# A change to a kernel

A Trainium2 kernel in raw Bass. Each change is traced through the code before it is run; then its result is given, and at the end why.

## The inputs

From the reference program:

~~~python
kernel_name = 'mk_seq_preln_d2_jaxref_r8_4417a1'
~~~

The reference program's inputs, by name, type and shape:

~~~text
L0_attn_x: float32 [2, 1024, 128]
L0_attn_ln1_g: float32 [2, 128]
L0_attn_ln1_b: float32 [2, 128]
L0_attn_ln2_g: float32 [2, 128]
L0_attn_ln2_b: float32 [2, 128]
L0_attn_wq: float32 [2, 128, 128]
L0_attn_bq: float32 [2, 128]
L0_attn_wk: float32 [2, 128, 128]
L0_attn_bk: float32 [2, 128]
L0_attn_wv: float32 [2, 128, 128]
L0_attn_bv: float32 [2, 128]
L0_attn_wo: float32 [2, 128, 128]
L0_attn_w1: float32 [2, 128, 512]
L0_attn_b1: float32 [2, 512]
L0_attn_w2: float32 [2, 512, 128]
L0_ffn_wqkv: float32 [2, 128, 1536]
L0_ffn_q_scale: float32 [2, 64]
L0_ffn_k_scale: float32 [2, 64]
L0_ffn_wo: float32 [2, 512, 128]
L0_ffn_ln_g: float32 [2, 128]
L0_ffn_ln_b: float32 [2, 128]
L0_ffn_w1: float32 [2, 128, 682]
L0_ffn_b1: float32 [2, 682]
L0_ffn_w2: float32 [2, 341, 128]
L0_ffn_b2: float32 [2, 128]
L1_attn_qkv_w: float32 [128, 384]
L1_attn_qkv_b: float32 [384]
L1_attn_rq_w: float32 [128, 32]
L1_attn_rq_b: float32 [32]
L1_attn_rkv_w: float32 [128, 64]
L1_attn_rkv_b: float32 [64]
L1_attn_rout_w: float32 [32, 128]
L1_attn_rout_b: float32 [128]
L1_attn_out_w: float32 [128, 128]
L1_attn_out_b: float32 [128]
L1_attn_gl_w: float32 [8, 1]
L1_attn_gr_w: float32 [8, 1]
L1_ffn_Wr: float32 [128, 64]
L1_ffn_br: float32 [64]
L1_ffn_Wup: float32 [64, 128, 32]
L1_ffn_bup: float32 [64, 32]
L1_ffn_Wgate: float32 [64, 128, 32]
L1_ffn_bgate: float32 [64, 32]
L1_ffn_Wdown: float32 [64, 32, 128]
L1_ffn_bdown: float32 [64, 128]
~~~

## The kernel

This version passes the check below. Parts that the changes do not touch are left out, as marked.

~~~python
from collections import namedtuple
from contextlib import ExitStack
import numpy as np
import concourse.bass as bass
from concourse import mybir
P = 128
T = 2048
SEQ = 1024
NB = T // SEQ
NT = T // P
TPS = SEQ // P
CH = 512
NCH = T // CH
# ... lines 14 to 20 left out
E = 64
EH = 32
GROUP = 64
# ... lines 24 to 36 left out
def build(nc, a, out):
    ctx = ExitStack()
    with ctx, nc.allow_non_contiguous_dma(reason="biases as columns, one element per partition"):
        uses = {}
        def sb(name, shape, dt=F32, stack=ctx):
            uses[name] = uses.get(name, 0) + 1
            return stack.enter_context(nc.sbuf_tensor(name if uses[name] == 1 else f"{name}_{uses[name]}", shape, dt))
        groups = {}
        def sems(phase, names, stack=ctx):
# ... lines 46 to 55 left out
        def chain(eng, sem, base=0):
            count = [0]
            def step(ins):
                count[0] += 1
                ins.then_inc(sem, 1)
                eng.wait_ge(sem, base + count[0])
            return step
        psb = ctx.enter_context(nc.psum_tensor("psb", [P, 8, CH], F32))
        X = sb("X", [P, T])
        H = sb("H", [P, T])
        XL = sb("XL", [P, T])
        ident = sb("ident", [P, P])
# ... lines 68 to 74 left out
        bank = [psb[:, i, :] for i in range(8)]
        def cs(c):
            return slice(c * CH, (c + 1) * CH)
# ... lines 78 to 80 left out
        def layer_norm(tag, src, dst, gain=None, bias=None, loads=None, shift=False, add=None, shifted=None, then=None, squares=None, twice=None, armed=None):
# ... lines 82 to 84 left out
            with ExitStack() as st:
# ... lines 86 to 109 left out
                with nc.Block() as block:
# ... lines 111 to 217 left out
                    def _(dve):
# ... lines 219 to 229 left out
                        def scale(c):
# ... lines 231 to 273 left out
        def full_attention(tag, QH, QL, KH, KL, V, scale, result, bias, loads):
            KB = SEQ // P
            units = [(n, h) for n in range(NT) for h in range(2)]
            NU = len(units)
# ... lines 278 to 573 left out
        def local_maxima(tag, Q, KM, masks, ends, first, MT):
            NG = 2 * NT
            g = scored, maxed, split, turned, moved, cleared = sems("maxima", "scored maxed split turned moved cleared")
            with ExitStack() as st:
                mx = sb(f"{tag}_mx", [P, NT, 4, 4], stack=st)
                parts = sb(f"{tag}_parts", [P, 2, 4, 8, 4], BF16, stack=st)
                rest = sb(f"{tag}_rest", [P, 2, 4, 4], stack=st)
# ... lines 581 to 794 left out
        lg, lb, bo = (sb(f"F_c{n}", [P, 1], stack=fst) for n in range(3))
# ... lines 796 to 840 left out
        with ExitStack() as st:
# ... lines 842 to 866 left out
            loaded, turned, kept, made = sems("start", "loaded turned kept made")
# ... lines 868 to 900 left out
            for l in range(LAYERS):
                with ExitStack() as sa:
# ... lines 903 to 911 left out
                    with ExitStack() as sc:
# ... lines 913 to 942 left out
                        def combine(dve, scale):
                            def rest(n):
# ... lines 945 to 1001 left out
                with ExitStack() as sa:
# ... lines 1003 to 1027 left out
                    def activate(act, finish):
# ... lines 1029 to 1031 left out
                        for u in range(4 * NCH):
# ... lines 1033 to 1035 left out
                            act.activation(sg[:, u % 2, :], bank[u % 4], ACT.Sigmoid, bias=bhs[:, u % 4:u % 4 + 1],
                                           scale=1.702).then_inc(sig_rdy, 1)
# ... lines 1038 to 1063 left out
        with ExitStack() as st:
            layer_norm("n3", X, H, add=H, shifted=XL)
            for l in range(LAYERS):
                with ExitStack() as sa:
# ... lines 1068 to 1074 left out
                    with ExitStack() as sc:
# ... lines 1076 to 1173 left out
                        def activate(act, exp):
                            def stage(n, o):
                                act.activation(hst[:, o, :], hs[:, ds(n * P, P)], ACT.Copy).then_inc(staged, 1)
                            def tile(n, o, first, last):
# ... lines 1178 to 1181 left out
                                act.activation(V[:, ds(n, 1), :, :].rearrange("p o h d -> p (o h d)"), bank[4], ACT.Copy).then_inc(v_kept, 1)
                                if not last:
                                    stage(n + 2, o)
                                act.wait_ge(summed, n + 1)
                                act.activation(rn[:, o, :], rn[:, o, :], ACT.Sqrt).then_inc(rooted, 1)
                            def keep(n):
                                act.wait_ge(turned, n + 1)
                                act.activation(QT[:, :, ds(n * P, P)], bank[5].rearrange("p (j n) -> p j n", n=P), ACT.Copy).then_inc(q_kept, 1)
                                act.activation(KT[:, :, ds(P + n * P, P)], bank[6].rearrange("p (j n) -> p j n", n=P), ACT.Copy).then_inc(k_kept, 1)
# ... lines 1191 to 1212 left out
                g = loaded, drawn, a_rdy, g_rdy, gelu_rdy, hid_out, sum_rdy, added, tabled = sems(
# ... lines 1214 to 1250 left out
                with ExitStack() as sa:
                    gl = sb("F_gl", [P, 2, CH], stack=sa)
                    hb = sb("F_hb", [P, 2, CH], stack=sa)
                    NJ = len(FFN_BLOCKS)
                    NU = NCH * NJ
                    def fetch(sp):
                        if more:
                            issue(sp, drawn, table_parts(l + 1))
                            sp.wait_ge(loaded, issue(sp, loaded, window_weights(l + 1)))
                        else:
                            sp.wait_ge(loaded, issue(sp, loaded, g_weights()))
# ... lines 1262 to 1276 left out
                    def multiply(pe, ready, distribute):
# ... lines 1278 to 1282 left out
                        for u in range(NU):
# ... lines 1284 to 1289 left out
                            pe.matmul(psb[0:m, 2 * (u % 2), :], F_w1[:, FFN_HID + o:FFN_HID + o + m], XL[:, cs(c)], start=True, stop=True).then_inc(g_rdy, 1)
                            pe.matmul(psb[0:m, 2 * (u % 2) + 1, :], F_w1[:, o:o + m], XL[:, cs(c)], start=True, stop=True).then_inc(a_rdy, 1)
# ... lines 1292 to 1299 left out
                    def activate(act, finish):
                        finish(0)
                        act.activation(warm[:], eps[:, 0:1], ACT.Gelu)
                        for u in range(NU):
# ... lines 1304 to 1308 left out
                            act.activation(gl[0:m, u % 2, :], psb[0:m, 2 * (u % 2), :], ACT.Gelu, bias=bag[0:m, 3 + j:4 + j]).then_inc(gelu_rdy, 1)
# ... lines 1310 to 1342 left out
        LH = 4
        LD = LH * DH
        LT = H
        with ExitStack() as st:
            with ExitStack() as sa:
# ... lines 1348 to 1353 left out
                g = loaded, qk_rdy, q_out, k_out, v_rdy, v_out, masked = sems("G1", "loaded qk_rdy q_out k_out v_rdy v_out masked", st)
                def fetch(sp):
                    sp.dma_start(bits[:].bitcast(U16), a["c_bits"]).then_inc(loaded, 16)
                    sp.wait_ge(loaded, 16)
# ... lines 1358 to 1360 left out
                def multiply(pe, ready, distribute):
                    for c in range(NCH):
                        o = 3 * (c % 2)
                        pe.wait_ge(ready, c + 1)
                        for i, out_ in enumerate((q_out, k_out)):
                            if c >= 2:
                                pe.wait_ge(out_, c - 1)
                            pe.matmul(bank[o + i], wqkv[:, i * P:(i + 1) * P], XL[:, cs(c)], start=True, stop=True).then_inc(qk_rdy, 1)
# ... lines 1369 to 1392 left out
                def activate(act, finish):
                    for c in range(NCH):
                        o = 3 * (c % 2)
                        act.wait_ge(qk_rdy, 2 * c + 1)
                        act.activation(QN[:, cs(c)], bank[o], ACT.Identity, bias=bqkv[:, 0:1]).then_inc(q_out, 1)
                        act.wait_ge(qk_rdy, 2 * c + 2)
                        act.activation(KN[:, cs(c)], bank[o + 1], ACT.Identity, bias=bqkv[:, 1:2]).then_inc(k_out, 1)
                        act.wait_ge(v_rdy, c + 1)
                        for j in range(4):
                            own = VM[:, 4 * c + j, :].rearrange("p (h n) -> p h n", h=4)[:, :, 0:P].rearrange("p h (q n) -> p h q n", q=4)[:, :, :, 0:DH]
                            act.activation(own, psb[:, o + 2, j * P:(j + 1) * P].rearrange("p (q h d) -> p h q d", q=4, h=4), ACT.Copy).then_inc(v_out, 1)
# ... lines 1404 to 1420 left out
                g = (rq_rdy, proj, rq_out, keyed, valued, wturned, wkept, composed, settled, emptied, scored, maxed, split, turned, moved, remoted,
                     rescored, exped, mixed, blanked, inverted, latent, rem_rdy, gate_rdy, gate, diff, prod, out_rdy, added) = sems(
# ... lines 1423 to 1430 left out
                rest = sb("G_lrest", [P, 2, NCH, 2, LH], stack=sa)
# ... lines 1432 to 1449 left out
                def multiply(pe, pooled, summed, closed):
                    pe.wait_ge(pooled, 3)
                    pe.wait_ge(summed, 2 * NT - 2)
# ... lines 1453 to 1462 left out
                    pe.wait_ge(summed, 2 * NT)
                    pe.transpose(psb[:, 7, 0:P], wrout[:], ident[:]).then_inc(wturned, 1)
# ... lines 1465 to 1471 left out
                    for f in range(2):
# ... lines 1473 to 1486 left out
                        last.then_inc(scored, 1)
                    for f in range(2):
                        pe.wait_ge(split, 5 * (f + 1))
# ... lines 1490 to 1493 left out
                        last.then_inc(turned, 1)
# ... lines 1495 to 1510 left out
                    for f in range(2):
                        pe.wait_ge(exped, f + 1)
# ... lines 1513 to 1521 left out
                    def remote_gate(c):
                        pe.matmul(bank[c], W23[lane(c), 0:P], LO[lane(c), :], start=False, stop=True, tile_position=(LD * c, 0),
                                  skip_group_check=True).then_inc(gate_rdy, 1)
# ... lines 1525 to 1548 left out
                def activate(act):
                    act.wait_ge(rq_rdy, 1)
                    act.activation(rq[:], bank[4], ACT.Identity, bias=brq[:, 0:1]).then_inc(rq_out, 1)
                    act.wait_ge(wturned, 1)
                    act.activation(wT[:], psb[:, 7, 0:P], ACT.Copy).then_inc(wkept, 1)
                    act.wait_ge(composed, 1)
                    act.activation(W23[:], psb[:, 7, P:3 * P], ACT.Copy)
                    act.activation(bout2[:], psb[:, 7, 3 * P + 1:3 * P + 2], ACT.Identity, bias=bout[:, 0:1])
                    act.activation(cst[:, 0:1], psb[:, 7, 3 * P:3 * P + 1], ACT.Copy).then_inc(settled, 1)
                    act.wait_ge(turned, 1)
                    act.activation(mt[:, part(0)], bank[0][:, part(0)], ACT.Copy).then_inc(moved, 1)
                    for f in range(2):
                        act.wait_ge(rescored, f + 1)
                        act.activation(pr.rearrange("p o (c f x) -> p c f o x", c=NCH, f=2)[:, :, f, :, :],
                                       psb[:, 4 * f:4 * f + 4, :].rearrange("p c (o x) -> p c o x", o=2), ACT.Exp, scale=DH ** -0.5).then_inc(exped, 1)
                    act.activation(warm[:], eps[:, 0:1], ACT.Sigmoid)
                    act.wait_ge(settled, 1)
                    for i, c in enumerate(ORDER):
                        act.wait_ge(gate_rdy, i + 1)
                        act.activation(gt[:, cs(c)], bank[c], ACT.Sigmoid, bias=cst[:, 0:1]).then_inc(gate, 1)
                def side(pool):
                    pool.memset(parts[:], 0.0).then_inc(emptied, 1)
                    pool.wait_ge(emptied, 1)
                    for f in range(2):
                        step = chain(pool, split, 5 * f)
# ... lines 1574 to 1579 left out
                        step(pool.tensor_tensor(rest[:, 0, :, :, :], m, slot[0], ALU.subtract))
                        step(pool.tensor_copy(slot[1], rest[:, 0, :, :, :]))
                        step(pool.tensor_tensor(rest[:, 1, :, :, :], rest[:, 0, :, :, :], slot[1], ALU.subtract))
                        step(pool.tensor_copy(slot[2], rest[:, 1, :, :, :]))
                def combine(dve, close):
# ... lines 1585 to 1591 left out
                    for f in range(2):
                        dve.wait_ge(scored, f + 1)
# ... lines 1594 to 1599 left out
                    dve.wait_ge(turned, 2)
# ... lines 1601 to 1651 left out
        with ExitStack() as st:
            wr = sb("M_wr", [P, E], stack=st)
            br = sb("M_br", [P, E], stack=st)
# ... lines 1655 to 1657 left out
            bu, bg = (sb(f"M_{n}", [P, 3], stack=st) for n in ("bu", "bg"))
# ... lines 1659 to 1663 left out
            def up_weights(b, o):
                return [(wu[:, o, :].rearrange("p (e h) -> p e h", h=EH), a["L1_ffn_Wup"][ds(4 * b, 4)].rearrange("e d h -> d e h")),
                        (wg[:, o, :].rearrange("p (e h) -> p e h", h=EH), a["L1_ffn_Wgate"][ds(4 * b, 4)].rearrange("e d h -> d e h")),
                        (bu[:, o:o + 1], a["L1_ffn_bup"].rearrange("e (h o) -> (e h) o", o=1)[ds(b * P, P), :]),
                        (bg[:, o:o + 1], a["L1_ffn_bgate"].rearrange("e (h o) -> (e h) o", o=1)[ds(b * P, P), :])]
# ... lines 1669 to 1674 left out
                return 16 * len(parts)
            layer_norm("n6", X, XL, loads=lambda sp, sem: issue(
                sp, sem, [(wr[:], a["L1_ffn_Wr"]), (br[:], a["L1_ffn_br"].rearrange("(o e) -> o e", o=1).broadcast_to([P, E])),
                          (qi[:], a["c_ranks"].rearrange("p (o n) -> p o n", o=2)), (tri[:], a["c_before"])] + up_weights(0, 0) + up_weights(1, 1)))
            hall = sb("M_hall", [P, EBLK * T], stack=st)
# ... lines 1680 to 1690 stand in the diff
            half_steps, p = [], 1
            while p < SEQ:
                k = p
                while k:
                    half_steps.append((p, k))
# ... lines 1696 to 1728 stand in the diff
                onesb = sb("M_onesb", [P, 1], BF16, stack=sa)
                onesf = sb("M_onesf", [P, 1], stack=sa)
                fold, carry = centres
                selr = sb("M_selr", [P, 2, P], F32R, stack=sa)
                hb = raw_gates[:, 0:2, :]
                m1 = sb("M_m1", [P, NT], stack=sa)
                G = sb("M_G", [P, NT], stack=sa)
                Gm = sb("M_Gm", [P, NT], stack=sa)
                Gc = sb("M_Gc", [P, NT], stack=sa)
                fewer = sb("M_fewer", [P, NT], stack=sa)
                picks = sb("M_picks", [P, NT], stack=sa)
                need = sb("M_need", [P, 8], stack=sa)
# ... lines 1741 to 1762 stand in the diff
                        for o in range(2):
                            sp.wait_ge(down_n, (2 * i + o - 1) * NCH)
                            issue(sp, down_load[o], down_weights(2 * i + o, o))
                    o = out.rearrange("b (n p) d -> p (b n) d", p=P)
                    for c in range(NCH):
# ... lines 1768 to 1771 left out
                        sp.dma_start(o[:, 4 * c:4 * c + 4, :], H[:, cs(c)].rearrange("p (j n) -> p j n", n=P)).then_inc(stored, 16)
                    sp.wait_ge(stored, 16 * NCH)
                @block.tensor
                def _(pe):
                    def unit(u):
                        b, c = divmod(u, NCH)
                        k = pair_bank[u]
                        if c == 0 and b >= 2:
# ... lines 1780 to 1792 stand in the diff
                            last = pe.matmul(psb[:, h, t * E:(t + 1) * E], XL[:, (h * TPS + t) * P:(h * TPS + t + 1) * P], wr[:], start=True, stop=True)
# ... lines 1794 to 1807 stand in the diff
                            last = pe.transpose(Gb[:, n * P:(n + 1) * P], Gc[:, n:n + 1].broadcast_to([P, P]), ident[:])
                        last.then_inc(spread, 1)
                    for i, m in enumerate(reversed(range(NT))):
                        pe.wait_ge(less, i + 1)
                        for n in range(m + 1, NT):
                            pe.matmul(psb[:, 3, n:n + 1], less_b[:, m % 2, n * P:(n + 1) * P], onesb[:], start=False, stop=False,
                                      skip_group_check=True)
                        pe.wait_ge(tied, i + 1)
                        pe.matmul(psb[:, 3, m:m + 1], tied_b[:, m % 2, :], onesb[:], start=(i == 0), stop=(i == NT - 1),
                                  skip_group_check=True).then_inc(counted, 1)
                        if 1 <= i <= NCH:
                            c = i - 1
                            if c:
                                pe.wait_ge(xkept, c)
                            for j in range(4):
# ... lines 1823 to 1844 stand in the diff
                        pe.wait_ge(hid, u + 1)
                        for j in range(4):
                            last = pe.matmul(psb[:, 4 + c, j * P:(j + 1) * P], hb[:, c % 2, j * P:(j + 1) * P], wd[:, o, :],
                                             start=False, stop=True, skip_group_check=True)
                        last.then_inc(down_n, 1)
                    def pair(i, first):
                        for o in range(2):
                            for c in range(NCH):
# ... lines 1853 to 1855 left out
                                if first and o == 0:
                                    pe.wait_ge(rest, c + 1)
# ... lines 1858 to 1864 left out
                                elif not (first and o == 0):
# ... lines 1866 to 1868 left out
                    def base():
                        pe.wait_ge(loaded, 16 * 6)
                        pe.wait_ge(xkept, NCH)
                        for t in range(NT):
                            if t % 4 == 0:
                                pe.wait_ge(rest, t // 4 + 1)
# ... lines 1875 to 1883 left out
                    down(EBLK * NCH - 1, NCH - 1, 1)
                @block.scalar
                def _(act):
                    def unit(u):
# ... lines 1888 to 1931 stand in the diff
                    with act.Fori(1, PAIRS) as i:
                        for o in range(2):
# ... lines 1934 to 1940 stand in the diff
                        act.activation(H[:, t * P:(t + 1) * P], psb[:, 4, t * P:(t + 1) * P], ACT.Identity,
                                       scale=rden[:, 2 * t:2 * t + 1]).then_inc(inverted, 1)
                @block.gpsimd
                def _(pool):
                    pool.memset(onesf[:], 1.0)
                    pool.memset(onesb[:], 1.0)
                    step = chain(pool, built)
                    step(pool.memset(carry[:], 0.0))
                    for r in range(2):
                        rows = slice(r * E, (r + 1) * E)
# ... lines 1951 to 1976 stand in the diff
                    for h in range(2):
                        dve.wait_ge(logit, h + 1)
                        step(dve.tensor_tensor(halves[h], psb[:, h, :].rearrange("p (t e) -> p t e", e=E),
                                               br[:, :].unsqueeze(1).broadcast_to([P, TPS, E]), ALU.add))
                        step(dve.tensor_reduce(tops[h], halves[h], AX, ALU.max))
                        dve.tensor_tensor(halves[h], halves[h], spreads[h], ALU.subtract).then_inc(shifted, 1)
                    for h in range(2):
# ... lines 1984 to 2015 stand in the diff
                    dve.tensor_reduce(G[:], ranked, AX, ALU.add).then_inc(summed, 1)
                    dve.wait_ge(summed, 1)
                    for h in range(2):
                        for o in range(2):
                            last = dve.tensor_copy(Gc[o * E:(o + 1) * E, h * TPS:(h + 1) * TPS],
# ... lines 2021 to 2028 stand in the diff
                            dve.wait_ge(spread, i // 4 + 1)
                        if i >= 2:
                            dve.wait_ge(counted, i - 1)
                        s = Gc[:, m:m + 1]
                        dve.tensor_scalar(less_b[:, m % 2, m * P:T], Gb[:, m * P:T], s, None, ALU.is_le, ALU.add, accum_out=fewer[:, m:m + 1]).then_inc(less, 1)
                        dve.scalar_tensor_tensor(out=tied_b[:, m % 2, :], in0=Gb[:, m * P:(m + 1) * P], scalar=s, in1=tri[:],
                                                 op0=ALU.is_equal, op1=ALU.mult).then_inc(tied, 1)
                    dve.wait_ge(less, NT)
                    dve.wait_ge(counted, NT)
                    step = chain(dve, rstep)
                    w1, w2, w3 = (FAB[:, i, :] for i in range(3))
                    step(dve.tensor_tensor(picks[:], psb[:, 3, 0:NT], fewer[:], ALU.subtract))
# ... lines 2041 to 2059 stand in the diff
                    for h in range(2):
                        r = slice(h * E, (h + 1) * E)
                        dve.tensor_tensor(FSF[:, h * SEQ:(h + 1) * SEQ], w1[r, :], ST[r, :], ALU.mult).then_inc(chosen, 1)
                    for c in range(NCH):
                        dve.wait_ge(split, c + 1)
                        if c % 2 == 0:
                            dve.wait_ge(chosen, c // 2 + 1)
                        dve.tensor_tensor(FS2[E:P, cs(c)], FSF[:, cs(c)], FS2[0:E, cs(c)], ALU.subtract).then_inc(rest, 1)
                    def pair(i, first):
                        for o in range(2):
                            for c in range(NCH):
# ... lines 2071 to 2073 left out
                                    dve.wait_ge(down_n, u - 1)
                                dve.tensor_tensor(hb[:, c % 2, :], hall[:, ds((2 * i + o) * T + c * CH, CH)], bank[c % 2],
                                                  ALU.mult).then_inc(hid, 1)
                                if first and u == 3:
                                    dve.wait_ge(totalled, 1)
# ... lines 2079 to 2085 stand in the diff
                    dve.wait_ge(xkept, NCH)
                    for t in range(4, NT):
                        if t % 4 == 0:
                            dve.wait_ge(down_n, EBLK * NCH - NCH + t // 4 + 1)
                        dve.scalar_tensor_tensor(out=H[:, t * P:(t + 1) * P], in0=psb[:, 4 + t // 4, t % 4 * P:(t % 4 + 1) * P],
                                                 scalar=rden[:, 2 * t:2 * t + 1], in1=X[:, t * P:(t + 1) * P],
                                                 op0=ALU.mult, op1=ALU.add).then_inc(normed, 1)
def constants():
# ... lines 2094 to 2112 left out
    c["c_xpos"] = np.ascontiguousarray(np.stack([x.reshape(TPS, P, 64).transpose(1, 0, 2).reshape(P, TPS * 64) for x in tabs], 1)
                                       .reshape(P, 4 * TPS * 64).astype(f))
# ... lines 2115 to 2136 left out
    parts += [np.where((g < 8) & (l >= 8 * t + g), f(NEG), f(0)) for t in range(TPS) for _ in range(2)]
# ... lines 2138 to 2141 left out
    c["c_select"] = np.tile((np.arange(E)[:, None] == np.arange(E * EH)[None, :] // EH).astype(f), (2, 1))
    c["c_before"] = (np.arange(P)[:, None] < np.arange(P)[None, :]).astype(f)
    i, m = np.arange(P)[:, None], np.arange(NT)[None, :]
    c["c_ranks"] = np.concatenate([NT * (i // E) + m + 1, BUDGET - P * (NT - m) + 0 * i], 1).astype(f)
# ... lines 2146 to 2169 left out
~~~

## The check

Each version is built for the chip and then run in the instruction-level simulator with its race detector on. The run must end, and the outputs must be finite and agree with the reference within bounds. A version can fail by a data race, a semaphore race, a deadlock, NaN or inf, wrong values, a read of memory that it has not written, or a refusal by the build. The simulator fills memory that was never written with NaN and refuses most reads of bytes that still belong to an earlier tile. The race detector takes semaphore waits and drains, with what follows from them, as order. Queue order serves between TensorE's matmuls and transposes, except in the row-tile case below; on another engine it does not order a compute instruction's write after an earlier compute instruction's read, whatever the distance. It also counts as data races, when nothing orders them, two engines on one PSUM bank and 32-partition quadrant, reads included; two matmuls from different row tiles of one tiling mode into one bank and quadrant; and two Pool instructions in which different Q7 cores both read or both write the same 16 partitions, the cores being counted from each operand's start partition. A wait on an engine's compute instruction covers its earlier compute instructions. Most reads of SBUF or PSUM bytes last written under another tensor's name are refused, padding included.

## Change 1, to the kernel above

~~~diff
--- before.py
+++ after.py
@@ -1680,11 +1680,11 @@
             SAB = sb("M_SAB", [P, 2, SEQ], stack=st)
             FSF = SAB[0:E, :, :].rearrange("p a n -> p (a n)")
             FS2 = sb("M_FS2", [P, T], F32R, stack=st)
-            g = (loaded, load0, load1, load2, up_rdy, gate_rdy, silu, gated, built, logit, soft, shifted, exped, scored, turned, lower, upper, kept,
-                 compared, ended, summed, spread, less, tied, counted, rstep, folded, chosen, split, rest, copied, joined, xturned, xkept,
+            g = (loaded, load0, load1, load2, up_rdy, gate_rdy, silu, built, logit, soft, shifted, exped, scored, turned, kept,
+                 compared, summed, spread, less, tied, counted, rstep, folded, chosen, split, rest, copied, joined, xturned, xkept,
                  down0, down1, picked, fs_rdy, hid, down_n, totalled, inverted, normed, closed, stored) = sems(
-                "M0", "loaded load0 load1 load2 up_rdy gate_rdy silu gated built logit soft shifted exped scored turned lower upper kept "
-                "compared ended summed spread less tied counted rstep folded chosen split rest copied joined xturned xkept "
+                "M0", "loaded load0 load1 load2 up_rdy gate_rdy silu built logit soft shifted exped scored turned kept "
+                "compared summed spread less tied counted rstep folded chosen split rest copied joined xturned xkept "
                 "down0 down1 picked fs_rdy hid down_n totalled inverted normed closed stored", st)
             load = (load0, load1, load2)
             down_load = (down0, down1)
@@ -1696,33 +1696,40 @@
                     k //= 2
                 p *= 2
             NHS = len(half_steps)
-            ends_to = np.cumsum([0] + [int(k != p) for p, k in half_steps]).tolist()
             full_steps, k = [], SEQ // 2
             while k >= GROUP:
                 full_steps.append(k)
                 k //= 2
-            def views(buf, p, k):
-                if k == p:
-                    v = buf.rearrange("p (b o k) -> p b o k", o=2, k=k)
-                    return v[:, :, 0, :], v[:, :, 1, :], None
-                v = buf.rearrange("p (b w) -> p b w", w=2 * p)
-                m = v[:, :, k:2 * p - k].rearrange("p b (m o k) -> p b m o k", o=2, k=k)
-                n = 2 * p // k
-                e = buf.rearrange("p (b c k) -> p b c k", c=n, k=k)[:, :, 0:n:n - 1, :]
-                return m[:, :, :, 0, :], m[:, :, :, 1, :], e
+            def views(buf, k):
+                v = buf.rearrange("p (m o k) -> p m o k", o=2, k=k)
+                return v[:, :, 0, :], v[:, :, 1, :]
+            def step_views(i, low, high, next_low, next_high, c):
+                p, k = half_steps[i]
+                n = half_steps[i + 1][0] // 2 if k == 1 else k // 2
+                lo = low.rearrange("p (m c n) -> p m c n", c=2, n=n)[:, :, c, :]
+                hi = high.rearrange("p (m c n) -> p m c n", c=2, n=n)
+                hi = hi[:, :, 1 - c, ::-1] if k == p and k > 2 else hi[:, :, 1 - c, :] if k == p and k > 1 else hi[:, :, c, :]
+                to = (next_low, next_high)[c]
+                if k == 1:
+                    to = to.rearrange("p (m n a) -> p m n a", a=2, n=n)
+                    return lo, hi, to[:, :, :, 0], to[:, :, :, 1]
+                to = to.rearrange("p (m a n) -> p m a n", a=2, n=n)
+                return lo, hi, to[:, :, 0, :], to[:, :, 1, :]
             NL = 4
             NU = EBLK * NCH
-            TAIL = 5
-            SLOTS = 12
-            LATE = NHS + 1
-            FIRST = NU - 17
-            pair_bank = [(6, 0, 2, 4)[u % 4] if u < NU - TAIL else 0 for u in range(NU)]
+            DURING, AFTER = 6, 4
+            TAIL = DURING + AFTER
+            SLOTS = 10
+            pair_bank = [2 + 2 * (u % 3) if u < NU - TAIL else 0 for u in range(NU)]
             ahead = [max([v for v in range(u) if pair_bank[v] == pair_bank[u]], default=None) for u in range(NU)]
             with ExitStack() as sa, nc.Block() as block:
                 ST = sb("M_ST", [P, SEQ], stack=sa)
                 FAB = sb("M_FAB", [P, 3, SEQ], stack=sa)
-                raw_gates = sb("M_gates", [P, SLOTS - 6, CH], stack=sa)
-                lg = FAB[:, 2, :].rearrange("p (t e) -> p t e", e=E)
+                raw_gates = sb("M_gates", [P, SLOTS - NCH, CH], stack=sa)
+                lg = FAB[:, 2, :].rearrange("p (t h e) -> p t h e", h=2, e=E)
+                lows = [SAB[:, 0, i * CH:(i + 1) * CH] for i in range(2)]
+                highs = [bank[i] for i in range(2)]
+                sign = sb("M_sign", [P, 1], stack=sa)
                 Gb = psb[:, 4:8, :].rearrange("p a n -> p (a n)")
                 less_b = SAB[:, :, :].rearrange("p a n -> p (a n)").bitcast(BF16).rearrange("p (a n) -> p a n", a=2)
                 tied_b = sb("M_tied", [P, 2, P], BF16, stack=sa)
@@ -1741,22 +1748,15 @@
                 def hall_of(u):
                     b, c = divmod(u, NCH)
                     return hall[:, b * T + c * CH:b * T + (c + 1) * CH]
-                def late_gate(u):
-                    i = u - FIRST
-                    k = i % SLOTS
-                    if k < 4:
-                        return H[:, cs(k)]
-                    return FAB[:, 2, cs(k - 4)] if k < 6 else raw_gates[:, k - 6, :]
-                def wait_read(engine, n):
-                    engine.wait_ge(gated, min(n, FIRST))
-                    if n > FIRST:
-                        engine.wait_ge(copied, n - FIRST)
+                def gate_of(u):
+                    k = u % SLOTS
+                    return H[:, cs(k)] if k < NCH else raw_gates[:, k - NCH, :]
                 @block.sync
                 def _(sp):
                     issue(sp, load[2], up_weights(2, 2))
                     issue(sp, loaded, [(bd[0:E, :], a["L1_ffn_bdown"]), (bd[E:P, :], a["L1_ffn_bdown"])] + down_weights(0, 0) + down_weights(1, 1))
                     for b in range(3, EBLK):
-                        wait_read(sp, (b - 2) * NCH)
+                        sp.wait_ge(copied, (b - 2) * NCH)
                         issue(sp, load[b % 3], up_weights(b, b % 3))
                     sp.wait_ge(loaded, 16 * 6)
                     with sp.Fori(1, PAIRS) as i:
@@ -1780,13 +1780,11 @@
                             pe.wait_ge(load[b % 3], (b // 3 + (b % 3 == 2)) * NL * 16)
                         if ahead[u] is not None:
                             pe.wait_ge(silu, ahead[u] + 1)
-                        elif u == 1:
-                            pe.wait_ge(soft, 3)
-                        elif u:
-                            pe.wait_ge(kept, u - 1)
+                        elif u == 2:
+                            pe.wait_ge(kept, 1)
                         pe.matmul(bank[k], wu[:, b % 3, :], XL[:, cs(c)], start=True, stop=True).then_inc(up_rdy, 1)
                         if ahead[u] is not None:
-                            wait_read(pe, ahead[u] + 1)
+                            pe.wait_ge(copied, ahead[u] + 1)
                         pe.matmul(bank[k + 1], wg[:, b % 3, :], XL[:, cs(c)], start=True, stop=True).then_inc(gate_rdy, 1)
                     for h in range(2):
                         for t in range(TPS):
@@ -1794,14 +1792,14 @@
                         last.then_inc(logit, 1)
                     unit(0)
                     unit(1)
-                    for h in range(2):
-                        pe.wait_ge(scored, h + 1)
-                        for t in range(TPS):
-                            last = pe.transpose(psb[0:E, 2 + 2 * h + t // 4, (t % 4) * P:(t % 4 + 1) * P], lg[:, h * TPS + t, :], ident[:])
+                    pe.wait_ge(scored, 2)
+                    for k in (0, 6):
+                        for t in (4, 5, 6, 7, 0, 1, 2, 3) if k == 0 else range(TPS):
+                            last = pe.transpose(psb[:, 1 - t // 4 if k == 0 else k + t // 4, (t % 4) * P:(t % 4 + 1) * P], lg[:, t, :, :].rearrange("p h e -> p (h e)"), ident[:])
                         last.then_inc(turned, 1)
                     for u in range(2, NU - TAIL):
                         unit(u)
-                    wait_read(pe, NU - TAIL)
+                    pe.wait_ge(copied, NU - TAIL)
                     pe.wait_ge(summed, 2)
                     for k in reversed(range(NCH)):
                         for n in range(4 * k, 4 * k + 4):
@@ -1823,22 +1821,21 @@
                                 t = 4 * c + j
                                 last = pe.transpose(psb[:, 2, j * P:(j + 1) * P], X[:, t * P:(t + 1) * P], ident[:])
                             last.then_inc(xturned, 1)
-                        if 7 <= i < 7 + TAIL:
+                        if 7 <= i < 7 + DURING:
                             unit(NU - TAIL + i - 7)
-                    wait_read(pe, NU)
+                    pe.wait_ge(xkept, NCH)
                     pe.wait_ge(built, 6)
                     pe.wait_ge(rstep, 3)
-                    pe.matmul(psb[:, 0, 0:1], fold[:], need[:, 0:1], start=True, stop=True).then_inc(folded, 1)
-                    def idle_products(n):
-                        for _ in range(n):
-                            pe.matmul(bank[1], fold[:], XL[:, 0:CH], start=True, stop=True)
+                    pe.matmul(psb[:, 2, 0:1], fold[:], need[:, 0:1], start=True, stop=True).then_inc(folded, 1)
                     pe.wait_ge(rstep, 7)
-                    pe.matmul(psb[:, 0, 2:3], fold[:], need[:, 3:4], start=True, stop=True).then_inc(folded, 1)
-                    idle_products(2)
+                    pe.matmul(psb[:, 2, 2:3], fold[:], need[:, 3:4], start=True, stop=True).then_inc(folded, 1)
+                    unit(NU - AFTER)
                     pe.wait_ge(rstep, 10)
-                    pe.matmul(psb[:, 0, 4:5], fold[:], need[:, 5:6], start=True, stop=False)
-                    pe.matmul(psb[:, 0, 4:5], carry[:], need[:, 6:7], start=False, stop=True).then_inc(folded, 1)
-                    idle_products(6)
+                    pe.matmul(psb[:, 2, 4:5], fold[:], need[:, 5:6], start=True, stop=False)
+                    pe.matmul(psb[:, 2, 4:5], carry[:], need[:, 6:7], start=False, stop=True).then_inc(folded, 1)
+                    for u in range(NU - AFTER + 1, NU):
+                        unit(u)
+                    pe.wait_ge(copied, NU)
                     def select(u, c, o):
                         pe.matmul(bank[c % 2], selr[:, o, :], FS2[:, cs(c)], start=True, stop=True).then_inc(fs_rdy, 1)
                     def down(u, c, o):
@@ -1888,44 +1885,31 @@
                         b, c = divmod(u, NCH)
                         act.wait_ge(up_rdy, u + 1)
                         act.activation(hall[:, b * T + c * CH:b * T + (c + 1) * CH], bank[pair_bank[u]], ACT.Silu, bias=bu[:, b % 3:b % 3 + 1]).then_inc(silu, 1)
-                        if u >= FIRST:
-                            act.wait_ge(gate_rdy, u + 1)
-                            if u - FIRST >= SLOTS:
-                                act.wait_ge(joined, u - FIRST - SLOTS + 1)
-                            act.activation(late_gate(u), bank[pair_bank[u] + 1], ACT.Identity, bias=bg[:, b % 3:b % 3 + 1]).then_inc(copied, 1)
+                        act.wait_ge(gate_rdy, u + 1)
+                        if u >= SLOTS:
+                            act.wait_ge(joined, u - SLOTS + 1)
+                        act.activation(gate_of(u), bank[pair_bank[u] + 1], ACT.Identity, bias=bg[:, b % 3:b % 3 + 1]).then_inc(copied, 1)
                     for h in range(2):
                         act.wait_ge(shifted, h + 1)
-                        act.activation(lg[:, h * TPS:(h + 1) * TPS, :], lg[:, h * TPS:(h + 1) * TPS, :], ACT.Exp).then_inc(exped, 1)
-                    halves = [psb[0:E, 2 + 2 * h:4 + 2 * h, :].rearrange("p a n -> p (a n)") for h in range(2)]
+                        act.activation(lg[:, :, h, :], lg[:, :, h, :], ACT.Exp).then_inc(exped, 1)
                     unit(0)
-                    act.wait_ge(turned, 1)
-                    act.activation(SAB[0:E, 0, :], halves[0], ACT.Copy).then_inc(lower, 1)
-                    act.activation(ST[0:E, :], halves[0], ACT.Copy).then_inc(kept, 1)
                     unit(1)
-                    act.wait_ge(upper, 1)
-                    act.activation(ST[E:P, :], halves[1], ACT.Copy).then_inc(kept, 1)
-                    unit(2)
-                    for i, (p, k) in enumerate(half_steps):
-                        _, _, e = views(SAB[:, i % 2, :], p, k)
-                        _, _, d = views(SAB[:, 1 - i % 2, :], p, k)
-                        if e is not None:
-                            act.wait_ge(compared, 2 * i)
-                            if ends_to[i]:
-                                act.wait_ge(ended, ends_to[i])
-                            act.activation(d, e, ACT.Copy).then_inc(ended, 1)
-                        unit(i + 3)
-                    for u in range(NHS + 3, NU - TAIL):
+                    act.wait_ge(turned, 2)
+                    act.activation(ST[:, :], psb[:, 6:8, :].rearrange("p a n -> p (a n)"), ACT.Identity, scale=sign[:, 0:1]).then_inc(kept, 1)
+                    for u in range(2, NU - TAIL):
                         unit(u)
                     for c in range(NCH):
                         act.wait_ge(xturned, c + 1)
                         act.activation(X[:, cs(c)], bank[2], ACT.Copy).then_inc(xkept, 1)
-                    for u in range(NU - TAIL, NU):
+                    for u in range(NU - TAIL, NU - AFTER):
                         unit(u)
                     act.wait_ge(built, 6)
                     act.activation(ones2[:], onesf[:, 0:1].broadcast_to([P, 2]), ACT.Copy)
                     act.wait_ge(loaded, 16 * 6)
                     for o in range(2):
                         act.activation(selr[:, o, :], sel[:, o, :], ACT.Copy).then_inc(picked, 1)
+                    for u in range(NU - AFTER, NU):
+                        unit(u)
                     for c in range(NCH):
                         act.wait_ge(chosen, c // 2 + 1)
                         act.activation(FS2[0:E, cs(c)], FSF[:, cs(c)], ACT.Copy).then_inc(split, 1)
@@ -1934,7 +1918,7 @@
                             act.wait_ge(down_load[o], i * 2 * 16)
                             act.wait_ge(fs_rdy, (2 * i + o - 1) * NCH)
                             act.activation(selr[:, o, :], sel[:, o, :], ACT.Copy).then_inc(picked, 1)
-                    act.wait_ge(joined, NU - FIRST)
+                    act.wait_ge(joined, NU)
                     act.wait_ge(inverted, 2)
                     act.wait_ge(down_n, EBLK * NCH - NCH + 1)
                     for t in range(4):
@@ -1951,26 +1935,18 @@
                         for h in range(2):
                             step(pool.tensor_copy(fold[rows, h * E:(h + 1) * E], ident[rows, rows]))
                     pool.tensor_copy(carry[0:E, E:P], ident[0:E, 0:E]).then_inc(built, 1)
-                    pool.wait_ge(spread, 1)
-                    for u in range(FIRST, NU):
-                        pool.wait_ge(copied, u - FIRST + 1)
-                        pool.tensor_tensor(hall_of(u), hall_of(u), late_gate(u), ALU.mult).then_inc(joined, 1)
-                    pool.wait_ge(joined, NU - FIRST)
+                    for u in range(NU):
+                        pool.wait_ge(copied, u + 1)
+                        pool.tensor_tensor(hall_of(u), hall_of(u), gate_of(u), ALU.mult).then_inc(joined, 1)
+                    pool.wait_ge(joined, NU)
                     pool.wait_ge(xkept, 1)
                     pool.wait_ge(inverted, 6)
                     pool.tensor_tensor(H[:, cs(0)], H[:, cs(0)], X[:, cs(0)], ALU.add).then_inc(closed, 1)
                 @block.vector
                 def _(dve):
-                    def unit(u):
-                        if u >= FIRST:
-                            return
-                        b = u // NCH
-                        h = hall_of(u)
-                        dve.wait_ge(silu, u + 1)
-                        dve.wait_ge(gate_rdy, u + 1)
-                        dve.scalar_tensor_tensor(out=h, in0=bank[pair_bank[u] + 1], scalar=bg[:, b % 3:b % 3 + 1], in1=h,
-                                                 op0=ALU.add, op1=ALU.mult).then_inc(gated, 1)
-                    halves = [lg[:, h * TPS:(h + 1) * TPS, :] for h in range(2)]
+                    for h in range(2):
+                        dve.memset(sign[h * E:(h + 1) * E, :], 1.0 - 2.0 * h)
+                    halves = [lg[:, :, h, :] for h in range(2)]
                     tops = [m1[:, h * TPS:(h + 1) * TPS] for h in range(2)]
                     spreads = [t.unsqueeze(2).broadcast_to([P, TPS, E]) for t in tops]
                     step = chain(dve, soft)
@@ -1984,32 +1960,34 @@
                         dve.wait_ge(exped, h + 1)
                         step(dve.tensor_reduce(tops[h], halves[h], AX, ALU.add))
                         step(dve.reciprocal(tops[h], tops[h]))
-                        dve.tensor_tensor(halves[h], halves[h], spreads[h], ALU.mult).then_inc(scored, 1)
-                    dve.wait_ge(turned, 2)
-                    dve.tensor_scalar(SAB[E:P, 0, :], psb[0:E, 4:6, :].rearrange("p a n -> p (a n)"), -1.0, None, ALU.mult).then_inc(upper, 1)
-                    dve.wait_ge(lower, 1)
-                    dve.wait_ge(upper, 1)
-                    for i, (p, k) in enumerate(half_steps):
-                        lo, hi, _ = views(SAB[:, i % 2, :], p, k)
-                        dlo, dhi, _ = views(SAB[:, 1 - i % 2, :], p, k)
+                        if h == 0:
+                            dve.tensor_tensor(halves[h], halves[h], spreads[h], ALU.mult).then_inc(scored, 1)
+                        else:
+                            dve.scalar_tensor_tensor(out=halves[h], in0=halves[h], scalar=-1.0, in1=spreads[h], op0=ALU.mult, op1=ALU.mult).then_inc(scored, 1)
+                    dve.wait_ge(turned, 1)
+                    dve.tensor_copy(lows[0], bank[1]).then_inc(compared, 1)
+                    dve.wait_ge(compared, 1)
+                    for i in range(NHS - 1):
                         if i:
-                            dve.wait_ge(compared, 2 * i)
-                        if ends_to[i]:
-                            dve.wait_ge(ended, ends_to[i])
-                        dve.tensor_tensor(dlo, lo, hi, ALU.max).then_inc(compared, 1)
-                        dve.tensor_tensor(dhi, lo, hi, ALU.min).then_inc(compared, 1)
-                        unit(i)
-                    step = chain(dve, compared, 2 * NHS)
-                    dve.wait_ge(compared, 2 * NHS)
-                    dve.wait_ge(ended, ends_to[NHS])
-                    step(dve.tensor_scalar(FAB[0:E, 0, :], SAB[E:P, NHS % 2, :], -1.0, None, ALU.mult))
-                    unit(NHS)
-                    dve.tensor_tensor(FAB[0:E, 1, :], SAB[0:E, NHS % 2, :], FAB[0:E, 0, :], ALU.max)
-                    step(dve.tensor_tensor(FAB[E:P, 1, :], SAB[0:E, NHS % 2, :], FAB[0:E, 0, :], ALU.min))
+                            dve.wait_ge(compared, 4 * i + 1)
+                        for c in range(2):
+                            lo, hi, dlo, dhi = step_views(i, lows[i % 2], highs[i % 2], lows[1 - i % 2], highs[1 - i % 2], c)
+                            dve.tensor_tensor(dlo, lo, hi, ALU.max).then_inc(compared, 1)
+                            dve.tensor_tensor(dhi, lo, hi, ALU.min).then_inc(compared, 1)
+                    LAST = NHS - 1
+                    dve.wait_ge(compared, 4 * LAST + 1)
+                    runs = SAB[:, 1, :]
+                    order = runs.rearrange("p (m a) -> p m a", a=2)
+                    dve.tensor_tensor(order[:, :, 0], lows[LAST % 2], highs[LAST % 2], ALU.max).then_inc(compared, 1)
+                    dve.tensor_tensor(order[:, :, 1], lows[LAST % 2], highs[LAST % 2], ALU.min).then_inc(compared, 1)
+                    step = chain(dve, compared, 4 * LAST + 3)
+                    dve.wait_ge(compared, 4 * LAST + 3)
+                    step(dve.tensor_scalar(FAB[0:E, 0, :], runs[E:P, :], -1.0, None, ALU.mult))
+                    dve.tensor_tensor(FAB[0:E, 1, :], runs[0:E, :], FAB[0:E, 0, :], ALU.max)
+                    step(dve.tensor_tensor(FAB[E:P, 1, :], runs[0:E, :], FAB[0:E, 0, :], ALU.min))
                     for i, k in enumerate(full_steps):
-                        lo, hi, _ = views(FAB[:, 1 - i % 2, :], k, k)
-                        dlo, dhi, _ = views(FAB[:, i % 2, :], k, k)
-                        unit(LATE + i)
+                        lo, hi = views(FAB[:, 1 - i % 2, :], k)
+                        dlo, dhi = views(FAB[:, i % 2, :], k)
                         dve.tensor_tensor(dlo, lo, hi, ALU.max)
                         step(dve.tensor_tensor(dhi, lo, hi, ALU.min))
                     ranked = FAB[:, 1 - len(full_steps) % 2, :].rearrange("p (q n) -> p q n", n=GROUP)
@@ -2021,8 +1999,6 @@
                                                    G[h * E:(h + 1) * E, :].rearrange("p (m o) -> p m o", o=2)[:, :, o])
                     last.then_inc(summed, 1)
                     dve.tensor_reduce(Gm[:], ranked, AX, ALU.min)
-                    for u in range(LATE + len(full_steps), FIRST):
-                        unit(u)
                     dve.wait_ge(built, 6)
                     for i, m in enumerate(reversed(range(NT))):
                         if i % 4 == 0:
@@ -2041,19 +2017,18 @@
                     step(dve.tensor_tensor(picks[:], picks[:], qi[:, 1, :], ALU.is_lt))
                     step(dve.tensor_reduce(need[:, 0:1], picks[:], AX, ALU.add))
                     dve.wait_ge(folded, 1)
-                    step(dve.tensor_copy(need[:, 1:2], psb[:, 0, 0:1]))
+                    step(dve.tensor_copy(need[:, 1:2], psb[:, 2, 0:1]))
                     step(dve.scalar_tensor_tensor(out=picks[:], in0=qi[:, 0, :], scalar=need[:, 1:2], in1=Gm[:], op0=ALU.is_equal, op1=ALU.mult))
                     step(dve.tensor_scalar(need[:, 2:3], need[:, 1:2], 0.0, BIG, ALU.is_equal, ALU.mult))
                     step(dve.tensor_reduce(need[:, 3:4], picks[:], AX, ALU.add))
                     dve.wait_ge(folded, 2)
-                    step(dve.tensor_tensor(need[:, 4:5], need[:, 2:3], psb[:, 0, 2:3], ALU.add))
+                    step(dve.tensor_tensor(need[:, 4:5], need[:, 2:3], psb[:, 2, 2:3], ALU.add))
                     dve.wait_ge(kept, 2)
                     step(dve.tensor_scalar(w2, ST[:, :], need[:, 4:5], None, ALU.is_equal, ALU.add, accum_out=need[:, 6:7]))
                     step(dve.tensor_scalar(w1, ST[:, :], need[:, 4:5], None, ALU.is_gt, ALU.add, accum_out=need[:, 5:6]))
-                    dve.wait_ge(joined, NU - FIRST)
                     step(dve.tensor_tensor_scan(w3, onesf[:, 0:1].broadcast_to([P, SEQ]), w2, 0.0, ALU.mult, ALU.add))
                     dve.wait_ge(folded, 3)
-                    step(dve.scalar_tensor_tensor(out=need[:, 0:1], in0=need[:, 1:2], scalar=float(GROUP), in1=psb[:, 0, 4:5],
+                    step(dve.scalar_tensor_tensor(out=need[:, 0:1], in0=need[:, 1:2], scalar=float(GROUP), in1=psb[:, 2, 4:5],
                                                   op0=ALU.mult, op1=ALU.subtract))
                     step(dve.scalar_tensor_tensor(out=w3, in0=w3, scalar=need[:, 0:1], in1=w2, op0=ALU.is_le, op1=ALU.mult))
                     step(dve.tensor_tensor(w1, w1, w3, ALU.add))
@@ -2079,7 +2054,9 @@
                                     dve.tensor_scalar(rden[:], psb[:, 2, 0:2 * NT], 1e-6, None, ALU.add).then_inc(inverted, 1)
                                     dve.wait_ge(inverted, 1)
                                     dve.reciprocal(rden[:], rden[:]).then_inc(inverted, 1)
+                    dve.wait_ge(joined, NU - SLOTS + 2)
                     pair(0, True)
+                    dve.wait_ge(joined, NU)
                     with dve.Fori(1, PAIRS) as i:
                         pair(i, False)
                     dve.wait_ge(inverted, 2)
~~~

### Trace

1. The diff, hunk by hunk.
- Semaphores `gated`, `lower`, `upper`, `ended` leave the M0 group.
- `views` is simplified and `step_views` added. TAIL becomes 10 (DURING 6, AFTER 4), SLOTS 10, and `pair_bank` is 2/4/6, or 0 in the tail.
- `lg` becomes [P, t, h, e] in FAB[:, 2]. `lows` lie in SAB[:, 0], `highs` are banks 0 and 1, and `sign` is [P, 1].
- Every gate is copied to `gate_of(u)` (H or raw_gates). sync waits on `copied`.
- PE: unit 2 waits `kept` 1; transposes go to banks 1, 0, then 6, 7; folds move to bank 2; units 60..63 go among the folds; the idle products go.
- ACT: gate copies for all units; one ST copy; the end-column copies go; units 60..63 come after `picked`.
- Pool multiplies all units. DVE loses its units.
- DVE: `sign` memsets, negated half 1, a sort across SBUF and PSUM, folds read from bank 2, a `joined` wait dropped before the scan, and two `joined` waits added around `pair(0, True)`.

2. Constants. NCH = 4, and E·EH/128 gives EBLK = 16, so NU = 64. NHS = 1+2+...+10 = 55 and LAST = 54. The tail starts at u = 54. `raw_gates` keeps 6 slots, since 10 − 4 equals the old 12 − 6; space grows only by `sign`.

3. Are banks 0 and 1 free when transposed into? They held the logits, which DVE reads in its add. PE waits `scored` 2, which follows both adds on DVE. Transposes for t = 4..7 fill bank 1 and for t = 0..3 bank 0, then `turned` 1. Banks 6 and 7 are filled next, then `turned` 2. Units 0 and 1 occupy banks 2..5, so nothing overlaps. Each transposed operand is `lg[:, t]`, 2·64 = 128 contiguous columns, giving 128 output partitions.

4. Is `sign` written before ACT reads it? DVE issues both memsets at its start. ACT waits `turned` 2, which follows `scored` 2 on DVE, and a wait on that instruction covers the earlier memsets. The partition starts are 0 and 64. The half with h = 1 is negated by DVE and restored by scale −1, so ST receives the plain scores.

5. Sort, first trip. `tensor_copy(lows[0], bank[1])` gives `compared` 1, and DVE waits for it. At i = 0 it reads lows[0] and bank 0 and writes lows[1] and bank 1. Bank 1's last reader was the waited copy. Each instruction has one PSUM tensor input and fp32 output, so the operands are legal.
- Middle trip, i = 27: the wait is for 109 = 1 + 4·27, every earlier compare, which orders both read-after-write and write-after-read between the ping-pong halves.
- Last, i = 54: the wait is 217, reached after 54·4 + 1. The results go to SAB[:, 1], disjoint from lows[0] in SAB[:, 0]. Then `compared` 219 is awaited, with 217 + 2 increments behind it. The chain's base 4·54+3 = 219 agrees.

6. Shapes in `step_views`. For i = 0, p = k = 1, the next p is 2 and n = 1: `lo` is [P, 256, 1], `to` splits 512 as (256, 1, 2), and the shapes match. For k > 1, n = k/2: at k = 512, n = 256, m = 1, and `hi` takes the other half, reversed. At i = 53 the next entry, half_steps[54], exists. Whether the builder accepts `::-1` is not shown; the Trainium skill's VectorE engine details describe step −1 as a valid element step, so nothing printed refuses it. The sorting permutation is not proved further here.

7. PE units. Unit 2 (banks 6 and 7) waits `kept` 1, which is ACT's read of those banks. Unit 3 (banks 2 and 3) waits `silu` 1 and `copied` 1. Unit 53 has `ahead` 50. Unit 54 in bank 0 has `ahead` None; does anything order it after the sort's use of banks 0 and 1? PE has passed `summed` 2, which DVE raises after the sort. That closes it. Gb in banks 4..7 is guarded by `copied` 54.

8. Gate slots. ACT at u = 10 waits `joined` 1, the read of slot 0. Pool at u waits `copied` u+1, which also covers the Silu write of `hall_of(u)` earlier on ACT. `hb` shares slots 4 and 5, last used by u = 54 and 55; DVE waits `joined` 56 before pair 0. That is exact. FAB[:, 2] holds no gates now, so dropping `joined` before the scan leaves no reader behind.

9. Folds. The first waits `xkept` 4, ACT's last read of bank 2. The second waits `rstep` 7, after DVE's copy from bank 2 (step 4 of that chain). The third waits `rstep` 10. Unit 60 comes after `folded` 2 and needs earlier ACT work.

10. `kept`, by count. The removed lines held two increments: `act.activation(ST[0:E, :], ...)` and `act.activation(ST[E:P, :], ...)`, each `.then_inc(kept, 1)`. The new ACT stream has one: `act.activation(ST[:, :], ..., scale=sign[:, 0:1]).then_inc(kept, 1)`, outside any loop. Its waiters are PE at unit 2, `pe.wait_ge(kept, 1)`, which is met, and DVE. Was DVE's wait lowered too? In the fold hunk the line `dve.wait_ge(kept, 2)` stands as context, unchanged, just before the `is_equal` instruction that writes `w2`.

11. Could another instruction supply the second count? The printed ACT, PE, Pool and DVE streams of this Block contain none. The `kept` of the "start" group is a separate earlier set. The left-out lines of the block lie in the output store, the down pairs and `base`; they are unchanged, and the old pair of increments alone accounted for the 2.

12. Consequence. DVE reaches `rstep` 8 (the sum with bank 2) and then waits with `kept` = 1 for ever. PE is issued through unit 60 and stops at `pe.wait_ge(rstep, 10)`. ACT completes unit 60 and waits for `up_rdy` 62. Pool waits for `copied` 62. `chosen` never rises, so ACT could not proceed even with the remaining units. The sync engine cannot store.

13. Weighing. Buffers and bank handovers before this point close: the riskiest, unit 54 over the sort's banks, is closed by `pe.wait_ge(summed, 2)`. The missing `kept` increment stops every schedule. A builder objection to the reversed view, or an unseen race, would come earlier but has no printed support. The forecast is that the kernel hangs at `dve.wait_ge(kept, 2)`.

Verdict before the run: it deadlocks (chance of passing: 3 in 100).

### Result

The version deadlocked.

~~~text
DeadlockException: Deadlock detected!
simulate(): machine quiescent with 44 timeline(s) still parked — deadlock:
  core 0 I-14486: parked on SemWait { wait: SyncWait { sync_type: semaphore, id: 167, ant_name: Some("M0_rstep"), wait_mode: sem_ge_imm, wait_value: Some(10), wait_reg: None }, receive_overhead_ns: 29 }
  core 0 I-15011: parked on SemWait { wait: SyncWait { sync_type: semaphore, id: 197, ant_name: Some("M0_up_rdy"), wait_mode: sem_ge_imm, wait_value: Some(62), wait_reg: None }, receive_overhead_ns: 8 }
  core 0 I-15201: parked on SemWait { wait: SyncWait { sync_type: semaphore, id: 242, ant_name: Some("M0_copied"), wait_mode: sem_ge_imm, wait_value: Some(62), wait_reg: None }, receive_overhead_ns: 35 }
[cut]
~~~

## Trying a fix

Steps 10 to 12 already found it: `kept` gets one increment, DVE waits for 2. The message's parked waits, `M0_rstep` 10 on PE, `M0_up_rdy` 62 on ACT and `M0_copied` 62 on Pool, are that step's; DVE's own line is cut. The single ST copy makes 1 the full count.

~~~diff
--- before.py
+++ after.py
@@ -2024,5 +2024,5 @@
                     dve.wait_ge(folded, 2)
                     step(dve.tensor_tensor(need[:, 4:5], need[:, 2:3], psb[:, 2, 2:3], ALU.add))
-                    dve.wait_ge(kept, 2)
+                    dve.wait_ge(kept, 1)
                     step(dve.tensor_scalar(w2, ST[:, :], need[:, 4:5], None, ALU.is_equal, ALU.add, accum_out=need[:, 6:7]))
                     step(dve.tensor_scalar(w1, ST[:, :], need[:, 4:5], None, ALU.is_gt, ALU.add, accum_out=need[:, 5:6]))
~~~

With the wait at 1, DVE passes once ACT has written all of ST, so `rstep` reaches 10 and PE, ACT and Pool go on through unit 63. The wait still covers the whole ST write. No buffer or count changes elsewhere. The risk is a second fault the hang hid: the order of the sort's reversed views, or a race around `hb`, FS2 or H after the folds. The traced handovers there close, so passing is likely. Chance of passing: 82 in 100.

The patched version passed the check.

The run confirms that one increment of `kept` suffices and that no second fault stood behind the hang; the patched version was not run on a chip. The patch cures the fault: the wait for 1 covers the whole ST write, and it gives up no part of the change. No other printed wait on this `kept` needs mending. "The traced handovers there close" reaches `hb` in step 8, and H there only as gate slots; no step traces the writes to H after the folds, or FS2's.

## Why change 1 failed

The deciding rule is arithmetic in the code: a wait cannot pass a total that its increments never reach. Before the change, the two copies into `ST[0:E, :]` and `ST[E:P, :]` each raised `kept` and so met DVE's wait. A chip would hang too (not run). The Trainium skill's page on debugging hangs names unsatisfiable semaphore waits as a usual cause.

The trace in hindsight. The forecast was right, and steps 10 to 12 decided it.

Step 3 is false in "Transposes for t = 4..7 fill bank 1 and for t = 0..3 bank 0": `1 - t // 4` gives bank 0 for t = 4..7 and bank 1 for t = 0..3. Step 1 makes the same slip in "transposes go to banks 1, 0": bank 0 is filled first. Both banks are still filled before `turned` 1, so step 3's ordering conclusion holds.

The patched version settles step 6's doubts about `::-1` and the sorting permutation, within the check. It also shows that no added increment of `kept` was needed, the point where step 11 touched left-out lines. The trace named no second fault, and the run showed none.

To carry over. When a change alters how often a semaphore is incremented, as when two instructions that each increment it are merged into one, recount its total and compare it with every wait on that semaphore, including those on unchanged context lines of other engines.
